# A change to a kernel

A Trainium2 kernel in raw Bass for eight cores. Each change is traced through the code before it is run; then its result is given, and at the end why.

## The inputs

From the reference program:

~~~python
kernel_name = 'mk_recurrent_d1_jaxref_2048_9c1908'
def setup_inputs(seed: int = 0):
    np.random.seed(seed)
    _w = jnp.asarray
    def _L0_attn_setup():
        import jax, jax.numpy as jnp
        import numpy as np
        B, T, FEATS, HEAD = (2, 2048, 2048, 16)
        DIM_HEAD = FEATS // HEAD
        EPS = float(jnp.finfo(jnp.float32).eps)
        def _rms_norm(u, g):
            return u * jax.lax.rsqrt(jnp.mean(u * u, axis=-1, keepdims=True) + EPS) * g
        key = jax.random.key(seed)
        kx, kw = jax.random.split(key)
        x = jax.random.normal(kx, (B, T, FEATS), dtype=jnp.float32)
        W = jax.random.normal(kw, (FEATS, FEATS), dtype=jnp.float32) / np.sqrt(FEATS)
        g1 = jnp.ones((DIM_HEAD,), dtype=jnp.float32)
        g2 = jnp.ones((DIM_HEAD,), dtype=jnp.float32)
        g3 = jnp.ones((DIM_HEAD,), dtype=jnp.float32)
        return {'x': x, 'W': W, 'g1': g1, 'g2': g2, 'g3': g3}
    _L0_attn_in = _L0_attn_setup()
    def _L0_ffn_setup():
        import jax, jax.numpy as jnp
        import numpy as np
        HIDDEN = 2048
        INTER = 8192
        B, S = (4, 1024)
        def _qmatmul(x, w_int8, scale):
            y = jnp.einsum('bsh,ho->bso', x, w_int8.astype(x.dtype))
            return y * scale
        key = jax.random.key(seed)
        ks = jax.random.split(key, 7)
        x = jax.random.normal(ks[0], (B, S, HIDDEN), dtype=jnp.float32)
        w_gate = jax.random.randint(ks[1], (HIDDEN, INTER), -128, 128, dtype=jnp.int32).astype(jnp.int8)
        w_up = jax.random.randint(ks[2], (HIDDEN, INTER), -128, 128, dtype=jnp.int32).astype(jnp.int8)
        w_down = jax.random.randint(ks[3], (INTER, HIDDEN), -128, 128, dtype=jnp.int32).astype(jnp.int8)
        s_gate = jax.random.uniform(ks[4], (INTER,), dtype=jnp.float32) * 0.02 + 0.001
        s_up = jax.random.uniform(ks[5], (INTER,), dtype=jnp.float32) * 0.02 + 0.001
        s_down = jax.random.uniform(ks[6], (HIDDEN,), dtype=jnp.float32) * 0.02 + 0.001
        return {'x': x, 'w_gate': w_gate, 'w_up': w_up, 'w_down': w_down, 's_gate': s_gate, 's_up': s_up, 's_down': s_down}
    _L0_ffn_in = _L0_ffn_setup()
    _d = {
        "L0_attn_x": _L0_attn_in["x"],
        "L0_attn_W": _L0_attn_in["W"],
        "L0_attn_g1": _L0_attn_in["g1"],
        "L0_attn_g2": _L0_attn_in["g2"],
        "L0_attn_g3": _L0_attn_in["g3"],
        "L0_ffn_w_gate": _L0_ffn_in["w_gate"],
        "L0_ffn_w_up": _L0_ffn_in["w_up"],
        "L0_ffn_w_down": _L0_ffn_in["w_down"],
        "L0_ffn_s_gate": _L0_ffn_in["s_gate"],
        "L0_ffn_s_up": _L0_ffn_in["s_up"],
        "L0_ffn_s_down": _L0_ffn_in["s_down"],
    }
    _x0 = _d["L0_attn_x"]
    _d["L0_attn_x"] = jax.random.normal(jax.random.fold_in(jax.random.key(seed), 1), (4, 2048, 2048), dtype=_x0.dtype)
    del _x0
    return _d
~~~

## The kernel

This version passes the check below. Parts that the changes do not touch are left out, as marked.

~~~python
import numpy as np
import ml_dtypes
import concourse.bass as bass
import concourse.mybir as mybir
from concourse.bass_utils import run_bass_kernel_spmd
from contextlib import ExitStack
F32 = mybir.dt.float32
BF16 = mybir.dt.bfloat16
I8 = mybir.dt.int8
AF = mybir.ActivationFunctionType
AX = mybir.AxisListType
ALU = mybir.AluOpType
KB = 1024
NTB = 16
NH = 16
NT = 2048
NC = 2048
ITOT = 8192
SEMAPHORES = (
    "ident_in", "small_in", "consts_set", "gq_set",
    "x_in0", "x_in1", "x_in2", "x_in3", "x_in4", "xT_in0", "xT_in1",
    "first_in0", "first_in1", "first_gate", "first_up", "first_tanh", "first_gated", "first_fused",
    "ln_part", "ln_mean", "ln_set", "ln_rstd", "xn_set", "xn_turned", "xnT_set", "xnT_copied",
    "w_done", "w_sq", "w_red", "w_rs", "rn_set",
    "shift_max", "shift_set",
    "rnT_in0", "rnT_in1", "rnTq_set", "att_done", "exp_done",
    "cs_done", "cs_copied", "s_all", "rs_set", "sel_set", "f_high", "f_set", "f_turned", "frow_set", "f_spread", "fbc_set", "z_set", "y_done", "y_set",
    "early_gate", "early_up", "early_tanh", "early_gated", "early_fused",
    "s_done", "s_staged", "s_out0", "s_out1",
    "sd_in", "gu_done", "silu_set", "fuse_set",
    "dn_group", "dn_done", "dn_scaled", "dn_silu", "dn_gated", "dn_out",
)
def build():
    nc = bass.Bass("TRN2", target_bir_lowering=False)
    x_in = nc.dram_tensor("x_in", [NT, NC], F32, kind="ExternalInput")
    wt_in = nc.dram_tensor("wt_in", [NC, NC], F32, kind="ExternalInput")
    ws_in = nc.dram_tensor("ws_in", [NC, NC], F32, kind="ExternalInput")
    g1_in = nc.dram_tensor("g1_in", [128, 1], F32, kind="ExternalInput")
    g2_in = nc.dram_tensor("g2_in", [128, 1], F32, kind="ExternalInput")
    g3_in = nc.dram_tensor("g3_in", [128, 1], F32, kind="ExternalInput")
    wgu_in = nc.dram_tensor("wgu_in", [64, 128, 2, 16, 128], I8, kind="ExternalInput")
    wd_in = nc.dram_tensor("wd_in", [64, 128, 4, 512], I8, kind="ExternalInput")
    sg_in = nc.dram_tensor("sg_in", [128, 64], F32, kind="ExternalInput")
    su_in = nc.dram_tensor("su_in", [128, 64], F32, kind="ExternalInput")
    sd_in = nc.dram_tensor("sd_in", [1, NC], F32, kind="ExternalInput")
    id_in = nc.dram_tensor("id_in", [128, 128], BF16, kind="ExternalInput")
    out_hbm = nc.dram_tensor("out", [1024, NC], F32, kind="ExternalOutput")
    s_dram = nc.dram_tensor("s_dram", [1024, NC], BF16, kind="Internal")
    base = (nc.sbuf_base + 31) & ~31
    def sb(name, shape, dtype, off):
        return nc.alloc_sbuf_tensor_at(name, shape, dtype, offset=base + off)
    xnT_lo = sb("xnT_lo", [128, 16, 1024], BF16, 0)
    rn = sb("rn", [128, 16, 2048], BF16, 32 * KB)
    whT = sb("whT", [128, 16, 2048], BF16, 96 * KB)
    E = sb("E", [128, 24, 1024], BF16, 96 * KB)
    fuse_a = sb("fuse_a", [128, 4, 1024], BF16, 192 * KB)
    fuse_b = sb("fuse_b", [128, 2, 1024], BF16, 203 * KB)
    fuse_c = sb("fuse_c", [128, 2, 1024], BF16, 156 * KB)
    fuse_d = sb("fuse_d", [128, 56, 1024], BF16, 32 * KB)
    fuse_e = sb("fuse_e", [128, 1024], BF16, 150 * KB)
    wgu_first = [sb(f"wgu_first{i}", [128, 2, 16, 128], BF16, 80 * KB + i * 8 * KB)
                 for i in range(2)]
    wgu = [sb(f"wgu{i}", [128, 2, 16, 128], BF16, 160 * KB + i * 8 * KB) for i in range(4)]
    wdb = [sb(f"wdb{i}", [128, 4, 512], BF16, 160 * KB + i * 4 * KB) for i in range(8)]
    silu_t = [sb(f"silu_t{i}", [128, 512], F32, 144 * KB + 2 * KB * i) for i in range(2)]
    sd_bc = sb("sd_bc", [128, 2048], F32, 0)
# ... lines 67 to 69 left out
    dsl = [sb(f"dsl{i}", [128, 512], F32, 24 * KB + i * 2 * KB) for i in range(2)]
    outs_t = [sb(f"outs_t{i}", [128, 512], F32, o * KB) for i, o in enumerate((28, 30, 144, 146))]
    x_t = [sb(f"x_t{i}", [128, 2048], F32, o)
           for i, o in enumerate((160 * KB, 168 * KB, 192 * KB, 32 * KB))]
    xn_t = [sb(f"xn_t{i}", [128, 2048], BF16, 176 * KB + i * 4 * KB) for i in range(2)]
    xnT_t = [sb(f"xnT_t{i}", [128, 16, 128], BF16, 184 * KB + i * 4 * KB) for i in range(2)]
    rnT = [sb(f"rnT{i}", [128, 16, 128], BF16, 160 * KB + i * 4 * KB) for i in range(2)]
    rnTq = [sb(f"rnTq{i}", [128, 16, 128], BF16, 168 * KB + i * 4 * KB) for i in range(2)]
    f_bc = sb("f_bc", [128, 1024], F32, 144 * KB)
    sel = sb("sel", [16, 8, 128], BF16, 148 * KB)
    early_e = sb("early_e", [128, 512], F32, 152 * KB)
    early_g = sb("early_g", [128, 512], F32, 154 * KB)
    ws = [sb(f"ws{i}", [128, 2048], BF16, o * KB) for i, o in enumerate(
        (160, 164, 168, 172, 128, 132, 136, 140, 104))]
    w_sq = [sb(f"w_sq{i}", [128, 512], F32, 203 * KB + i * 2 * KB) for i in range(2)]
    s_stage = [sb(f"s_stage{i}", [128, 2048], BF16, 96 * KB + i * 4 * KB) for i in range(2)]
    sml = 200 * KB
    gv = sb("gv", [128, 4], F32, sml + 64)
    ln_part = [sb(f"ln_part{i}", [128, 4, 6], F32, sml + 640 + 128 * i) for i in range(2)]
    ln_mv = [sb(f"ln_mv{i}", [128, 2], F32, sml + 96 + 32 * i) for i in range(2)]
    ln_sb = [sb(f"ln_sb{i}", [128, 2], F32, sml + 160 + 448 * i) for i in range(2)]
    S1 = [sb(f"S1_{i}", [128, 16], F32, sml + 192 + 64 * i) for i in range(2)]
    S2 = [sb(f"S2_{i}", [128, 16], F32, sml + 320 + 64 * i) for i in range(2)]
    Sc = sb("Sc", [128, 16], F32, sml + 448)
    rS = [sb(f"rS{i}", [128, 16], F32, sml + o) for i, o in enumerate((512, 2880))]
    f_hl = sb("f_hl", [128, 16], BF16, sml + 2944)
    shift = sb("shift", [128, 2], F32, sml + 576)
    ones_c = sb("ones_c", [128, 1], BF16, sml)
    eps = sb("eps", [128, 2], F32, sml + 32)
    rmsS = [sb(f"rmsS{i}", [128, 4], F32, sml + 896 + 32 * i) for i in range(2)]
    rsv = [sb(f"rsv{i}", [128, 8], F32, sml + 960 + 32 * i) for i in range(2)]
    sgv = sb("sgv", [128, 64], F32, sml + 1024)
    suv = sb("suv", [128, 64], F32, sml + 1280)
    ident = sb("ident", [128, 128], BF16, sml + 1536)
    gr1 = sb("gr1", [128, 128], F32, sml + 1792)
    hsg = sb("hsg", [128, 16], F32, sml + 2816)
    hgu = sb("hgu", [128, 16], F32, sml + 2976)
    frow = sb("frow", [16, 128], BF16, sml + 1792)
    gr2 = sb("gr2", [128, 128], F32, sml + 2304)
    with ExitStack() as ctx:
        PS = ctx.enter_context(nc.psum_tensor("PS", [128, 4096], F32))
        sem = {n: ctx.enter_context(nc.semaphore(n)) for n in SEMAPHORES}
        x_ld = [sem["x_in0"], sem["x_in1"], sem["x_in2"], sem["x_in3"]]
        xT_ld = [sem["xT_in0"], sem["xT_in1"]]
        wt_ld = [ctx.enter_context(nc.semaphore(f"wt_in{i}")) for i in range(8)]
        ws_ld = [ctx.enter_context(nc.semaphore(f"ws_in{i}")) for i in range(16)]
        wgu_ld = [ctx.enter_context(nc.semaphore(f"wgu_in{i}")) for i in range(4)]
        wd_ld = [ctx.enter_context(nc.semaphore(f"wd_in{i}")) for i in range(8)]
        xr_ld = [ctx.enter_context(nc.semaphore(f"xr_in{i}")) for i in range(4)]
        sb_ld = [ctx.enter_context(nc.semaphore(f"sb_in{i}")) for i in range(4)]
        o_st = [ctx.enter_context(nc.semaphore(f"out_st{i}")) for i in range(4)]
        rnT_ld = [sem["rnT_in0"], sem["rnT_in1"]]
        s_st = [sem["s_out0"], sem["s_out1"]]
        block = ctx.enter_context(nc.Block())
        UNITS = ([(tb, q) for q in range(4) for tb in range(4)]
                 + [(tb, q) for tb in range(4, 14) for q in range(4)]
                 + [(14, 0), (14, 1), (15, 0), (15, 1), (14, 2), (14, 3), (15, 2), (15, 3)])
        def unit_bank(i):
            return 512 * ((i + 2) % 6)
        def x_place(tb):
            return tb if tb < 4 else tb % 2
        def x_landed(tb):
            return 16 if tb < 4 else 16 * ((tb - 4) // 2 + 2)
        def last_unit(tb):
            return max(i for i, (tile, q) in enumerate(UNITS) if tile == tb)
        def turn_bank(tb, grp):
            return (2 + 4 * (tb == 1) + grp) % 8
        SLOTS = 24
        def row_block(row):
            return (row + 8) % 16
        def slot_of(s):
            if s < 16:
                return 8 + s // 2, 8 * (s % 2)
            return s - 16, 0
        def e_slot(h, row):
            return (16 * h + row) % 24
        EARLY = 20
        Y_SLOT = (8, 9, 10, 11, 12, 13, 14, 15, 16, 17, 19, 20, 22, 23)
        FILL = (1, 1, 3, 1, 3, 3, 3, 3, 2, 2, 2, 2, 1, 1, 1, 1, 1, 1, 0, 0, 0, 0, 0, 0)
        FILL_0 = (8,) * 2 + (4,) * 15 + (3, 2, 3, 3, 2, 3, 4)
        SUMS = {17: (0,), 18: (1, 2), 19: (3,), 20: (4,), 21: (5, 6), 22: (7,)}
        def unit_in(h):
            return h + 2
        def U(e):
            return (1, 3)[e] if e < 2 else e + 2
        LATE = EARLY + 2
        def wgu_place(blk):
            return 2 + blk % 2 if blk < 11 else blk % 4
        def wgu_loads(blk):
            return sum(wgu_place(b) == wgu_place(blk) for b in range(blk + 1))
        def fuse_at(blk):
            if blk < 4:
                return fuse_a[:, blk, :]
            if blk < 6:
                return fuse_b[:, blk - 4, :]
            if blk < 8:
                return fuse_c[:, blk - 6, :]
            if blk == 10:
                return fuse_e[:, :]
            return fuse_d[:, {8: 1, 9: 3, 11: 0, 12: 2}.get(blk, blk - 9), :]
        def early_bank(e):
            return 512 * {0: 6, 2: 6, 18: 0}.get(e, 4)
        def late_bank(u):
            return 1024 * ((u - LATE) % 4)
        def down_bank(rt):
            return 512 * ((rt + 4) % 8)
        WS_ORDER = tuple(range(1, 16)) + (0,)
        def ws_half(fc, half):
            if 1 <= fc < 7 or fc == 15:
                return rn[:, 2 * min(fc, 7) + half, 1024:2048]
            return ws[fc - 7 if fc else 8][:, 1024 * half:1024 * (half + 1)]
        @block.tensor
        def pe(t):
            t.wait_ge(sem["ident_in"], 16)
            def turn_xn(tb, grp):
                t.wait_ge(sem["xn_set"], tb + 1)
                if tb >= 2:
                    t.wait_ge(sem["xnT_set"], 4 * (tb - 2) + grp + 1)
                ofs = 512 * turn_bank(tb, grp)
                for kk in range(4):
                    k = grp * 4 + kk
                    mm = t.matmul(
                        PS[:, ofs + kk * 128:ofs + (kk + 1) * 128],
                        xn_t[tb % 2][:, 128 * k:128 * (k + 1)], ident[:, :],
                        start=True, stop=True)
                mm.then_inc(sem["xn_turned"], 1)
            def first_matmuls(b, up, half):
                ofs = 512 * ((6 + 2 * b + up) % 8) + 256 * half
                for k in range(16):
# ... lines 199 to 206 left out
                if half:
                    mm.then_inc(sem["first_up" if up else "first_gate"], 1)
            for tb in range(2):
                for grp in range(4):
# ... lines 211 to 223 left out
            for i, (tb, q) in enumerate(UNITS):
# ... lines 225 to 231 left out
                for k in range(16):
# ... lines 233 to 236 left out
                    mm = t.matmul(PS[:, pofs:pofs + 512], lhsT,
                                  whT[:, k, 512 * q:512 * (q + 1)],
                                  start=(k == 0), stop=(k == 15))
                mm.then_inc(sem["w_done"], 1)
            def y_matmul(h, m):
                row, n = divmod(m, 2)
                if n == 0:
                    t.wait_ge(sem["z_set"], 16 * h + row + 1)
                if m == 0:
                    t.wait_ge(sem["fbc_set"], h + 1)
                mm = t.matmul(PS[:, 3072 + 512 * n:3584 + 512 * n],
                              rn[:, h, 128 * row_block(row):128 * (row_block(row) + 1)],
                              E[:, e_slot(h, row), 512 * n:512 * (n + 1)],
                              start=(row == 0), stop=(row == 15))
                if m == 31:
                    mm.then_inc(sem["y_done"], 1)
            def early_matmul(e, m):
                blk, half = divmod(U(e), 2)
                up, k = divmod(m, 16)
                pofs = early_bank(e) + 512 * up
                if m == 0:
                    t.wait_ge(wgu_ld[wgu_place(blk)], 16 * wgu_loads(blk))
                    if e == 0:
                        t.wait_ge(sem["first_fused"], 2)
                    elif e == 1:
                        t.wait_ge(sem["rn_set"], 64)
                    elif e == 2:
                        t.wait_ge(sem["early_fused"], 1)
                    elif e <= 17:
                        t.wait_ge(sem["cs_copied"], e - 2)
                    elif e == 19:
                        t.wait_ge(sem["cs_copied"], NH)
                elif m == 16:
                    if 3 <= e <= 17:
                        t.wait_ge(sem["frow_set"], e - 2)
                    elif e == 19:
                        t.wait_ge(sem["frow_set"], NH)
                mm = t.matmul(PS[:, pofs:pofs + 512], wgu[wgu_place(blk)][:, up, k, :],
                              xnT_lo[:, k, 512 * half:512 * (half + 1)],
                              start=(k == 0), stop=(k == 15))
                if m == 15:
                    mm.then_inc(sem["early_gate"], 1)
                elif m == 31:
                    mm.then_inc(sem["early_up"], 1)
            def y_row(h, row):
                for n in range(2):
                    y_matmul(h, 2 * row + n)
            def turn_f(h):
                t.wait_ge(sem["f_set"], h + 1)
                t.wait_ge(sem["early_fused"], h + 3)
                t.matmul(PS[0:16, 2560:2688], f_hl[:, :], ident[:, :],
                         start=True, stop=True).then_inc(sem["f_turned"], 1)
            def spread_f(h):
                t.wait_ge(sem["frow_set"], h + 1)
                if h >= 1:
                    t.wait_ge(sem["y_set"], h)
                else:
                    t.wait_ge(sem["sel_set"], 1)
                for jb in range(8):
                    mm = t.matmul(PS[:, 3072 + 128 * jb:3072 + 128 * (jb + 1)], sel[:, jb, :],
                                  frow[:, :], start=True, stop=True)
                mm.then_inc(sem["f_spread"], 1)
            t.wait_ge(sem["consts_set"], 3)
            for h in range(NH):
                t.wait_ge(sem["rnTq_set"], h + 1)
                fill = 0
                for s in range(SLOTS):
                    if h == 0 and s < 2:
                        t.wait_ge(sem["rn_set"], 60 + 2 * s)
                    if SLOTS * h + s >= 2:
                        t.wait_ge(sem["exp_done"], SLOTS * h + s - 1)
                    rb, first = slot_of(s)
                    for n in range(2):
                        mm = t.matmul(
                            PS[:, 1024 * (s % 2) + 512 * n:1024 * (s % 2) + 512 * (n + 1)],
                            rnTq[h % 2][:, rb, :],
                            rnT[h % 2][:, first + 4 * n:first + 4 * (n + 1), :],
                            start=True, stop=True)
                    mm.then_inc(sem["att_done"], 1)
                    if h >= 1:
                        if h >= 2 and s < 2:
                            y_row(h - 2, 14 + s)
                        if s == 2:
                            turn_f(h - 1)
                        elif s == 3:
                            spread_f(h - 1)
# ... lines 323 to 325 left out
                        if s in Y_SLOT:
                            y_row(h - 1, Y_SLOT.index(s))
                    else:
                        for m in range(fill, fill + FILL_0[s]):
                            early_matmul(m // 32, m % 32)
                        fill += FILL_0[s]
                    if s == 17:
                        t.wait_ge(sem["early_gated"], unit_in(h) + 1 if h >= 1 else 2)
                    for jb in SUMS.get(s, ()):
                        for row in range(8):
                            mm = t.matmul(PS[:, 2048 + jb:2049 + jb],
                                          E[:, e_slot(h, row), 128 * jb:128 * (jb + 1)],
                                          ones_c[:, :], start=(row == 0), stop=(row == 7))
                        if jb == 7:
                            mm.then_inc(sem["cs_done"], 1)
            y_row(NH - 2, 14)
            y_row(NH - 2, 15)
            t.wait_ge(sem["exp_done"], SLOTS * NH - 1)
            for m in range(32):
                if m == 4:
                    turn_f(NH - 1)
                elif m == 12:
                    spread_f(NH - 1)
                early_matmul(18, m)
            for row in range(2):
                y_row(NH - 1, row)
            t.wait_ge(sem["exp_done"], SLOTS * NH)
            for m in range(32):
                early_matmul(19, m)
# ... lines 355 to 357 left out
            for tb, part in ([(0, WS_ORDER[:14]), (1, WS_ORDER[:14]), (0, WS_ORDER[14:]),
                              (1, WS_ORDER[14:])] + [(tb, WS_ORDER) for tb in range(2, 8)]):
                pofs = (tb % 2) * 2048
                if tb == 1:
                    t.wait_ge(sem["early_fused"], EARLY)
                    t.wait_ge(sem["y_set"], NH)
                elif tb >= 2:
                    t.wait_ge(sem["s_staged"], tb - 1)
                for fc in part:
                    if tb == 0:
                        if 2 <= fc <= 11:
                            y_row(NH - 1, 4 + fc)
                        t.wait_ge(ws_ld[fc], 32)
                    lhsT = rn[:, fc, 128 * tb:128 * (tb + 1)]
                    for n in range(4):
                        mm = t.matmul(
                            PS[:, pofs + 512 * n:pofs + 512 * (n + 1)],
                            lhsT, ws_half(fc, n // 2)[:, 512 * (n % 2):512 * (n % 2 + 1)],
                            start=(fc == 1), stop=(fc == 0))
                    if fc == 0:
                        mm.then_inc(sem["s_done"], 1)
            for u in range(LATE, 128):
                blk, half = divmod(u, 2)
                pg = late_bank(u)
                w = wgu[wgu_place(blk)]
                if half == 0:
                    t.wait_ge(wgu_ld[wgu_place(blk)], 16 * wgu_loads(blk))
                if u == LATE:
# ... lines 386 to 389 left out
                    t.wait_ge(sem["fuse_set"], u - LATE - 3)
# ... lines 391 to 394 left out
                for k in range(16):
                    mm = t.matmul(PS[:, pg + 512:pg + 1024], w[:, 1, k, :],
                                  xnT_lo[:, k, 512 * half:512 * (half + 1)],
                                  start=(k == 0), stop=(k == 15))
                mm.then_inc(sem["gu_done"], 1)
            for oc in range(4):
                for q in range(12):
                    grp = 16 * oc + q
                    t.wait_ge(wd_ld[grp % 8], 16 * (grp // 8 + 1))
                    for rt in range(8):
                        if grp == 0:
                            t.wait_ge(sem["fuse_set"], 125 - LATE + rt // 2)
# ... lines 407 to 413 left out
                        if rt == 7:
                            mm.then_inc(sem["dn_group"], 1)
                for rt in range(8):
                    for q in range(12, 16):
# ... lines 418 to 421 left out
                                t.wait_ge(sem["fuse_set"], 128 - LATE)
# ... lines 423 to 427 left out
                        if q == 15:
                            mm.then_inc(sem["dn_done"], 1)
                        elif rt == 7:
                            mm.then_inc(sem["dn_group"], 1)
        @block.vector
        def dve(v):
            def gains():
# ... lines 435 to 446 left out
                v.tensor_scalar(shift[:, 0:1], shift[:, 0:1], -(128.0 ** 0.5), 64.0,
                                ALU.mult, ALU.add).then_inc(sem["shift_set"], 1)
                v.wait_ge(sem["shift_set"], 1)
                v.tensor_scalar_min(shift[:, 1:2], shift[:, 0:1], 0.0).then_inc(sem["shift_set"], 1)
                v.tensor_scalar_mul(hsg[:, :], sgv[:, 0:16], 0.5).then_inc(sem["gq_set"], 1)
                v.wait_ge(sem["gq_set"], 3)
                v.tensor_mul(hgu[:, :], hsg[:, :], suv[:, 0:16]).then_inc(sem["gq_set"], 1)
            def stats(tb):
                for c in range(4):
# ... lines 456 to 468 left out
            def copy_xnT(tb, grp):
                ofs = 512 * turn_bank(tb, grp)
                v.wait_ge(sem["xn_turned"], 4 * tb + grp + 1)
                v.tensor_copy(xnT_lo[:, 4 * grp:4 * (grp + 1), 128 * tb:128 * (tb + 1)],
                              PS[:, ofs:ofs + 512]).then_inc(sem["xnT_set"], 1)
            def first_gate(b):
                ofs = 512 * ((6 + 2 * b) % 8)
                v.wait_ge(sem["first_tanh"], b + 1)
                if b:
                    v.wait_ge(sem["first_fused"], b)
                v.scalar_tensor_tensor(
                    w_sq[1][:, :], w_sq[0][:, :], 1.0, PS[:, ofs:ofs + 512],
                    ALU.add, ALU.mult).then_inc(sem["first_gated"], 1)
            def first_product(b):
                ofs = 512 * ((7 + 2 * b) % 8)
                v.wait_ge(sem["first_gated"], b + 1)
                v.wait_ge(sem["first_up"], b + 1)
                v.scalar_tensor_tensor(
                    fuse_at(b)[:, 0:512], PS[:, ofs:ofs + 512],
                    hgu[:, b:b + 1], w_sq[1][:, :],
                    ALU.mult, ALU.mult).then_inc(sem["first_fused"], 1)
            def sums(i):
                v.wait_ge(sem["w_sq"], i + 1)
                v.reduce_sum(rmsS[i % 2][:, :],
                             bass.AP(w_sq[i % 2], 0, [[512, 128], [128, 4], [1, 128]]),
                             axis=AX.X).then_inc(sem["w_red"], 1)
            def norm(i):
                tb, q = UNITS[i]
                v.wait_ge(sem["w_rs"], 2 * i + 2)
                v.tensor_tensor(
                    bass.AP(rn, 4 * q * 2048 + tb * 128, [[32768, 128], [2048, 4], [1, 128]]),
                    bass.AP(PS, unit_bank(i), [[4096, 128], [128, 4], [1, 128]]),
                    bass.AP(rsv[i % 2], 0, [[8, 128], [1, 4], [0, 128]]),
                    ALU.mult).then_inc(sem["rn_set"], 1)
# ... lines 503 to 513 left out
            for b in range(2):
                first_gate(b)
                first_product(b)
            def turned_and_scaled(h):
                v.wait_ge(rnT_ld[h % 2], 16 * (h // 2 + 1))
                v.tensor_scalar_mul(rnTq[h % 2][:, :, :], rnT[h % 2][:, :, :],
                                    gv[:, 2:3]).then_inc(sem["rnTq_set"], 1)
            def row_sums(h):
                v.wait_ge(sem["exp_done"], SLOTS * (h + 1))
                v.wait_ge(sem["cs_copied"], h + 1)
                v.tensor_add(Sc[:, :], S1[h % 2][:, :], S2[h % 2][:, :]).then_inc(sem["s_all"], 1)
                v.wait_ge(sem["s_all"], h + 1)
                v.reciprocal(rS[h % 2][:, :], Sc[:, :]).then_inc(sem["rs_set"], 1)
                v.wait_ge(sem["rs_set"], h + 1)
                if h >= 1:
                    v.wait_ge(sem["f_turned"], h)
                v.tensor_copy(f_hl[:, 0:8], rS[h % 2][:, 0:8]).then_inc(sem["f_high"], 1)
                v.wait_ge(sem["f_high"], h + 1)
                v.tensor_sub(f_hl[:, 8:16], rS[h % 2][:, 0:8],
                             f_hl[:, 0:8]).then_inc(sem["f_set"], 1)
            def rows_of_f(h):
                v.wait_ge(sem["f_turned"], h + 1)
                if h >= 1:
                    v.wait_ge(sem["f_spread"], h)
                v.tensor_copy(frow[:, :], PS[0:16, 2560:2688]).then_inc(sem["frow_set"], 1)
            def keep_f(h):
                v.wait_ge(sem["f_spread"], h + 1)
                if h >= 1:
                    v.wait_ge(sem["z_set"], 16 * h)
                v.tensor_copy(f_bc[:, :], PS[:, 3072:4096]).then_inc(sem["fbc_set"], 1)
            def scale_row(h, row):
                if row == 0:
                    v.wait_ge(sem["fbc_set"], h + 1)
                rb = row_block(row)
                v.scalar_tensor_tensor(
                    E[:, e_slot(h, row), :], f_bc[:, :], rS[h % 2][:, rb:rb + 1],
                    E[:, e_slot(h, row), :], ALU.add, ALU.mult).then_inc(sem["z_set"], 1)
            def result(h):
                v.wait_ge(sem["y_done"], h + 1)
                v.tensor_scalar_mul(rn[:, h, 0:1024], PS[:, 3072:4096],
                                    gv[:, 3:4]).then_inc(sem["y_set"], 1)
            def early_gate(e):
                pofs = early_bank(e)
                v.wait_ge(sem["early_tanh"], e + 1)
                if e >= 1:
                    v.wait_ge(sem["early_fused"], e)
                v.scalar_tensor_tensor(
                    early_g[:, :], early_e[:, :], 1.0, PS[:, pofs:pofs + 512],
                    ALU.add, ALU.mult).then_inc(sem["early_gated"], 1)
            def early_product(e):
                blk, half = divmod(U(e), 2)
                pofs = early_bank(e) + 512
                v.wait_ge(sem["early_gated"], e + 1)
                v.wait_ge(sem["early_up"], e + 1)
                v.scalar_tensor_tensor(
                    fuse_at(blk)[:, 512 * half:512 * (half + 1)], PS[:, pofs:pofs + 512],
                    hgu[:, blk:blk + 1], early_g[:, :],
                    ALU.mult, ALU.mult).then_inc(sem["early_fused"], 1)
# ... lines 572 to 580 left out
            v.tensor_tensor(sel[:, :, :], bass.AP(ident, 0, [[128, 16], [1, 8], [0, 128]]),
                            bass.AP(ident, 8, [[128, 16], [1, 8], [0, 128]]),
                            ALU.add).then_inc(sem["sel_set"], 1)
            for h in range(NH):
                if h >= 1:
# ... lines 586 to 595 left out
                else:
                    early_gate(0)
                    early_product(0)
                if h + 1 < NH:
                    if h >= 1:
                        v.wait_ge(sem["att_done"], SLOTS * h)
                    turned_and_scaled(h + 1)
                if h >= 1:
                    for row in range(10, 12):
                        scale_row(h - 1, row)
                    early_product(unit_in(h))
                    for row in range(12, 15):
                        scale_row(h - 1, row)
                else:
                    early_gate(1)
                    early_product(1)
                    early_gate(2)
                v.wait_ge(sem["cs_done"], h + 1)
                v.tensor_copy(S2[h % 2][:, 0:8], PS[:, 2048:2056]).then_inc(sem["cs_copied"], 1)
                if h >= 1:
                    scale_row(h - 1, 15)
                else:
                    early_product(2)
            row_sums(NH - 1)
            result(NH - 2)
            rows_of_f(NH - 1)
            keep_f(NH - 1)
            for row in range(2):
                scale_row(NH - 1, row)
            for e in (18, 19):
                early_gate(e)
                early_product(e)
                for row in range(6 * (e - 18) + 2, 6 * (e - 17) + 2):
                    scale_row(NH - 1, row)
            for row in range(14, 16):
                scale_row(NH - 1, row)
            result(NH - 1)
            for tb in range(8):
                v.wait_ge(sem["s_done"], tb + 1)
                if tb >= 2:
                    v.wait_ge(s_st[tb % 2], 16 * (tb // 2))
                v.tensor_copy(s_stage[tb % 2][:, :],
                              PS[:, (tb % 2) * 2048:(tb % 2) * 2048 + 2048]).then_inc(sem["s_staged"], 1)
            for u in range(LATE, 128):
                blk, half = divmod(u, 2)
                pu = late_bank(u) + 512
                v.wait_ge(sem["gu_done"], u - LATE + 1)
                v.wait_ge(sem["silu_set"], u - LATE + 1)
                if u == 82:
                    v.wait_ge(s_st[0], 64)
                    v.wait_ge(s_st[1], 64)
                v.scalar_tensor_tensor(
                    fuse_at(blk)[:, 512 * half:512 * (half + 1)], PS[:, pu:pu + 512],
                    suv[:, blk:blk + 1], silu_t[u % 2][:, :],
                    ALU.mult, ALU.mult).then_inc(sem["fuse_set"], 1)
            v.wait_ge(sem["sd_in"], 16)
            def span(i):
                return (0, 512) if i < 31 else (256 * (i - 31), 256 * (i - 30))
            def scale_bank(i):
                oc, rt = divmod(min(i, 31), 8)
                a, b = span(i)
                v.wait_ge(sem["dn_done"], min(i, 31) + 1)
                if i >= 2:
                    v.wait_ge(sem["dn_out"], i - 1)
                v.tensor_tensor(dsc[i % 2][:, a:b], PS[:, down_bank(rt) + a:down_bank(rt) + b],
                                sd_bc[:, 512 * oc + a:512 * oc + b],
                                ALU.mult).then_inc(sem["dn_scaled"], 1)
            def gate_and_add(i):
# ... lines 664 to 673 left out
                v.tensor_tensor(outs_t[t4][:, a:b], dsc[i % 2][:, a:b], xr_t[t4][:, a:b],
                                ALU.add).then_inc(sem["dn_out"], 1)
            scale_bank(0)
            for i in range(33):
# ... lines 678 to 685 left out
        def act(s):
# ... lines 687 to 714 left out
            def root(i):
                s.wait_ge(sem["w_red"], i + 1)
                if i >= 2:
                    s.wait_ge(sem["rn_set"], i - 1)
                s.activation(rsv[i % 2][:, 0:4], rmsS[i % 2][:, :], AF.Ln, bias=eps[:, 1:2],
                             scale=1.0).then_inc(sem["w_rs"], 1)
                s.wait_ge(sem["w_rs"], 2 * i + 1)
                s.activation(rsv[i % 2][:, 0:4], rsv[i % 2][:, 0:4], AF.Exp, bias=0.0,
                             scale=-0.5).then_inc(sem["w_rs"], 1)
            def copy_xnT(tb, grp):
                ofs = 512 * turn_bank(tb, grp)
                s.wait_ge(sem["xn_turned"], 4 * tb + grp + 1)
                s.copy(xnT_lo[:, 4 * grp:4 * (grp + 1), 128 * tb:128 * (tb + 1)],
                       PS[:, ofs:ofs + 512]).then_inc(sem["xnT_copied"], 1)
# ... lines 729 to 744 left out
            for i in range(64):
# ... lines 746 to 753 left out
                if i >= 1:
                    root(i - 1)
                if i % 4 == 1 and 9 <= i < 57:
                    normalize((i - 9) // 4 + 4)
            s.wait_ge(sem["shift_set"], 2)
            def early_tanh(e):
                blk, pofs = U(e) // 2, early_bank(e)
                s.wait_ge(sem["early_gate"], e + 1)
                if e >= 1:
                    s.wait_ge(sem["early_gated"], e)
                s.activation(early_e[:, :], PS[:, pofs:pofs + 512], AF.Tanh, bias=0.0,
                             scale=hsg[:, blk:blk + 1]).then_inc(sem["early_tanh"], 1)
            for h in range(NH):
                for sl in range(SLOTS):
                    rb, first = slot_of(sl)
                    scores = PS[:, 1024 * (sl % 2):1024 * (sl % 2 + 1)]
                    s.wait_ge(sem["att_done"], SLOTS * h + sl + 1)
                    if first:
                        dst, total = scores, S2[h % 2][:, rb:rb + 1]
                    else:
                        dst, total = E[:, e_slot(h, (rb + 8) % 16), :], S1[h % 2][:, rb:rb + 1]
                    s.activation(dst, scores, AF.Exp, bias=shift[:, 1:2], scale=1.0,
                                 accum_out=total).then_inc(sem["exp_done"], 1)
                    if h == 0 and sl == 0:
                        root(63)
                    if h == 0 and sl in (2, 10, 18):
                        early_tanh(sl // 8)
                    elif h >= 1 and sl == 7:
                        early_tanh(unit_in(h))
            for e in range(18, EARLY):
# ... lines 784 to 789 left out
                    s.wait_ge(sem["fuse_set"], i - 1)
# ... lines 791 to 800 left out
        def sp_queue(y):
            def load_x(tb):
                y.dma_start(out=x_t[x_place(tb)][:, :],
                            in_=x_in[128 * tb:128 * (tb + 1), :]).then_inc(x_ld[x_place(tb)], 16)
# ... lines 805 to 824 left out
            def turn(h):
                y.dma_start_transpose(
                    out=rnT[h % 2][:, :, :], in_=rn[:, h, :]).then_inc(rnT_ld[h % 2], 16)
            turn(0)
            for h in range(1, NH):
# ... lines 830 to 841 left out
            def load_x_and_s(i):
                oc, rt = divmod(i, 8)
                y.dma_start(out=xr_t[i % 4][:, :],
                            in_=x_in[128 * rt:128 * (rt + 1),
                                     512 * oc:512 * (oc + 1)]).then_inc(xr_ld[i % 4], 16)
                y.dma_start(out=s_sb[i % 4][:, :],
                            in_=s_dram[128 * rt:128 * (rt + 1),
                                       512 * oc:512 * (oc + 1)]).then_inc(sb_ld[i % 4], 16)
# ... lines 850 to 859 left out
            for i in range(4):
                y.wait_ge(o_st[i], 128 if i < 3 else 144)
        @block.gpsimd
        def pool(g):
            g.memset(eps[:, 0:1], 1e-5).then_inc(sem["consts_set"], 1)
            g.memset(eps[:, 1:2], 1.1920928955078125e-07).then_inc(sem["consts_set"], 1)
            g.memset(ones_c[:, :], 1.0).then_inc(sem["consts_set"], 1)
            g.wait_ge(x_ld[1], 16)
            for b in range(2):
# ... lines 869 to 879 left out
            def load_wgu(blk):
                if blk >= 2:
                    g.wait_ge(wgu_ld[wgu_place(blk)], 16 * (wgu_loads(blk) - 1))
                g.dma_start(out=wgu[wgu_place(blk)][:, :, :, :],
                            in_=wgu_in[blk, :, :, :, :]).then_inc(wgu_ld[wgu_place(blk)], 16)
            def load_ws(fc):
                for half in range(2):
                    g.dma_start(out=ws_half(fc, half),
                                in_=ws_in[128 * fc:128 * (fc + 1),
                                          1024 * half:1024 * (half + 1)]).then_inc(ws_ld[fc], 16)
            g.wait_ge(xT_ld[1], 96)
            load_wgu(0)
            g.wait_ge(sem["att_done"], 1)
            load_wgu(1)
            g.wait_ge(sem["early_up"], 1)
            load_wgu(2)
            for i in range(7):
                g.wait_ge(sem["early_up"], 2 * i + 2)
                load_wgu(i + 3)
                g.wait_ge(sem["y_set"], 2 * i + 2)
                if i >= 1:
                    load_ws(i)
            g.wait_ge(sem["early_up"], 16)
            load_wgu(10)
            g.wait_ge(sem["att_done"], SLOTS * (NH - 1))
            load_ws(7)
            load_ws(9)
            g.wait_ge(sem["early_up"], 18)
            load_wgu(11)
            g.wait_ge(sem["att_done"], SLOTS * NH)
            load_ws(8)
            load_ws(10)
            g.wait_ge(sem["y_done"], NH - 1)
            for fc in range(11, 15):
                load_ws(fc)
            g.wait_ge(sem["y_done"], NH)
            load_ws(15)
            load_ws(0)
            g.wait_ge(sem["s_done"], 8)
            for blk in range(12, 64):
                if blk >= 15:
                    g.wait_ge(sem["gu_done"], 2 * (blk - 14))
                load_wgu(blk)
            for grp in range(64):
                if grp < 8:
                    g.wait_ge(sem["gu_done"], 2 * (50 + grp // 2))
                else:
                    seen = grp - 7
                    g.wait_ge(sem["dn_group"], seen - seen // 16)
# ... lines 929 to 934 left out
_NC_CACHE = {}
def _get_nc():
    if "nc" not in _NC_CACHE:
        _NC_CACHE["nc"] = build()
    return _NC_CACHE["nc"]
def kernel(L0_attn_x, L0_attn_W, L0_attn_g1, L0_attn_g2, L0_attn_g3,
# ... lines 941 to 943 left out
    W = np.ascontiguousarray(np.asarray(L0_attn_W, dtype=np.float32))
# ... lines 945 to 982 left out
~~~

## The check

Each version is built for the chip and then run in the instruction-level simulator with its race detector on. The run must end, and the outputs must be finite and agree with the reference within bounds. A version can fail by a data race, a semaphore race, a deadlock, NaN or inf, wrong values, a read of memory that it has not written, or a refusal by the build. The simulator fills memory that was never written with NaN and refuses most reads of bytes that still belong to an earlier tile. The race detector takes semaphore waits and drains, with what follows from them, as order. Queue order serves between TensorE's matmuls and transposes, except in the row-tile case below; on another engine it does not order a compute instruction's write after an earlier compute instruction's read, whatever the distance. It also counts as data races, when nothing orders them, two engines on one PSUM bank and 32-partition quadrant, reads included; two matmuls from different row tiles of one tiling mode into one bank and quadrant; and two Pool instructions in which different Q7 cores both read or both write the same 16 partitions, the cores being counted from each operand's start partition. A wait on an engine's compute instruction covers its earlier compute instructions. Most reads of SBUF or PSUM bytes last written under another tensor's name are refused, padding included.

## Change 1, to the kernel above

~~~diff
--- before.py
+++ after.py
@@ -24,7 +24,7 @@
     "w_done", "w_sq", "w_red", "w_rs", "rn_set",
     "shift_max", "shift_set",
     "rnT_in0", "rnT_in1", "rnTq_set", "att_done", "exp_done",
-    "cs_done", "cs_copied", "s_all", "rs_set", "sel_set", "f_high", "f_set", "f_turned", "frow_set", "f_spread", "fbc_set", "z_set", "y_done", "y_set",
+    "cs_done", "cs_kept", "cs_copied", "s_all", "rs_set", "sel_set", "f_high", "f_set", "f_turned", "frow_set", "f_spread", "fbc_set", "z_set", "y_done", "y_set",
     "early_gate", "early_up", "early_tanh", "early_gated", "early_fused",
     "s_done", "s_staged", "s_out0", "s_out1",
     "sd_in", "gu_done", "silu_set", "fuse_set",
@@ -54,7 +54,8 @@
     whT = sb("whT", [128, 16, 2048], BF16, 96 * KB)
     E = sb("E", [128, 24, 1024], BF16, 96 * KB)
     fuse_a = sb("fuse_a", [128, 4, 1024], BF16, 192 * KB)
-    fuse_b = sb("fuse_b", [128, 2, 1024], BF16, 203 * KB)
+    fuse_b = sb("fuse_b", [128, 2, 1024], BF16, 202 * KB + 864)
+    XS = sb("XS", [128, 2560], BF16, 202 * KB + 864)
     fuse_c = sb("fuse_c", [128, 2, 1024], BF16, 156 * KB)
     fuse_d = sb("fuse_d", [128, 56, 1024], BF16, 32 * KB)
     fuse_e = sb("fuse_e", [128, 1024], BF16, 150 * KB)
@@ -91,8 +92,8 @@
     S1 = [sb(f"S1_{i}", [128, 16], F32, sml + 192 + 64 * i) for i in range(2)]
     S2 = [sb(f"S2_{i}", [128, 16], F32, sml + 320 + 64 * i) for i in range(2)]
     Sc = sb("Sc", [128, 16], F32, sml + 448)
-    rS = [sb(f"rS{i}", [128, 16], F32, sml + o) for i, o in enumerate((512, 2880))]
-    f_hl = sb("f_hl", [128, 16], BF16, sml + 2944)
+    rS = [sb(f"rS{i}", [128, 16], F32, sml + o) for i, o in enumerate((512, 2432))]
+    f_hl = sb("f_hl", [128, 16], BF16, sml + 2304)
     shift = sb("shift", [128, 2], F32, sml + 576)
     ones_c = sb("ones_c", [128, 1], BF16, sml)
     eps = sb("eps", [128, 2], F32, sml + 32)
@@ -103,7 +104,7 @@
     ident = sb("ident", [128, 128], BF16, sml + 1536)
     gr1 = sb("gr1", [128, 128], F32, sml + 1792)
     hsg = sb("hsg", [128, 16], F32, sml + 2816)
-    hgu = sb("hgu", [128, 16], F32, sml + 2976)
+    hgu = sb("hgu", [128, 16], F32, sml + 2560)
     frow = sb("frow", [16, 128], BF16, sml + 1792)
     gr2 = sb("gr2", [128, 128], F32, sml + 2304)
     with ExitStack() as ctx:
@@ -141,13 +142,18 @@
             if s < 16:
                 return 8 + s // 2, 8 * (s % 2)
             return s - 16, 0
+        def column_blocks(s):
+            rb, first = slot_of(s)
+            if not first:
+                return (0, 4)
+            return (12, 8) if rb < 12 else (12,)
         def e_slot(h, row):
             return (16 * h + row) % 24
         EARLY = 20
         Y_SLOT = (8, 9, 10, 11, 12, 13, 14, 15, 16, 17, 19, 20, 22, 23)
         FILL = (1, 1, 3, 1, 3, 3, 3, 3, 2, 2, 2, 2, 1, 1, 1, 1, 1, 1, 0, 0, 0, 0, 0, 0)
         FILL_0 = (8,) * 2 + (4,) * 15 + (3, 2, 3, 3, 2, 3, 4)
-        SUMS = {17: (0,), 18: (1, 2), 19: (3,), 20: (4,), 21: (5, 6), 22: (7,)}
+        SUMS = {17: (8, 9, 10, 11), 18: (0, 1), 19: (2,), 20: (3, 4), 21: (5,), 22: (6, 7)}
         def unit_in(h):
             return h + 2
         def U(e):
@@ -161,21 +167,23 @@
             if blk < 4:
                 return fuse_a[:, blk, :]
             if blk < 6:
-                return fuse_b[:, blk - 4, :]
-            if blk < 8:
-                return fuse_c[:, blk - 6, :]
+                return fuse_c[:, blk - 4, :]
             if blk == 10:
                 return fuse_e[:, :]
-            return fuse_d[:, {8: 1, 9: 3, 11: 0, 12: 2}.get(blk, blk - 9), :]
+            if blk == 63:
+                return fuse_b[:, 0, :]
+            return fuse_d[:, {6: 5, 7: 7, 8: 1, 9: 3, 11: 0, 12: 2, 13: 4, 14: 6}.get(blk, blk - 7), :]
         def early_bank(e):
             return 512 * {0: 6, 2: 6, 18: 0}.get(e, 4)
         def late_bank(u):
             return 1024 * ((u - LATE) % 4)
         def down_bank(rt):
             return 512 * ((rt + 4) % 8)
-        WS_ORDER = tuple(range(1, 16)) + (0,)
+        WS_ORDER = tuple(range(2, 15)) + (1, 15, 0)
         def ws_half(fc, half):
-            if 1 <= fc < 7 or fc == 15:
+            if fc == 1:
+                return fuse_b[:, half, :]
+            if 2 <= fc < 7 or fc == 15:
                 return rn[:, 2 * min(fc, 7) + half, 1024:2048]
             return ws[fc - 7 if fc else 8][:, 1024 * half:1024 * (half + 1)]
         @block.tensor
@@ -263,8 +271,10 @@
                     elif e == 2:
                         t.wait_ge(sem["early_fused"], 1)
                     elif e <= 17:
+                        t.wait_ge(sem["cs_kept"], e - 2)
                         t.wait_ge(sem["cs_copied"], e - 2)
                     elif e == 19:
+                        t.wait_ge(sem["cs_kept"], NH)
                         t.wait_ge(sem["cs_copied"], NH)
                 elif m == 16:
                     if 3 <= e <= 17:
@@ -305,12 +315,11 @@
                         t.wait_ge(sem["rn_set"], 60 + 2 * s)
                     if SLOTS * h + s >= 2:
                         t.wait_ge(sem["exp_done"], SLOTS * h + s - 1)
-                    rb, first = slot_of(s)
-                    for n in range(2):
+                    rb = slot_of(s)[0]
+                    for n, cb in enumerate(column_blocks(s)):
                         mm = t.matmul(
                             PS[:, 1024 * (s % 2) + 512 * n:1024 * (s % 2) + 512 * (n + 1)],
-                            rnTq[h % 2][:, rb, :],
-                            rnT[h % 2][:, first + 4 * n:first + 4 * (n + 1), :],
+                            rnTq[h % 2][:, rb, :], rnT[h % 2][:, cb:cb + 4, :],
                             start=True, stop=True)
                     mm.then_inc(sem["att_done"], 1)
                     if h >= 1:
@@ -332,10 +341,15 @@
                     if s == 17:
                         t.wait_ge(sem["early_gated"], unit_in(h) + 1 if h >= 1 else 2)
                     for jb in SUMS.get(s, ()):
-                        for row in range(8):
-                            mm = t.matmul(PS[:, 2048 + jb:2049 + jb],
-                                          E[:, e_slot(h, row), 128 * jb:128 * (jb + 1)],
-                                          ones_c[:, :], start=(row == 0), stop=(row == 7))
+                        if jb < 8:
+                            parts = [E[:, e_slot(h, row), 128 * jb:128 * (jb + 1)]
+                                     for row in range(8)]
+                        else:
+                            parts = [XS[:, 512 * row + 128 * (jb - 8):512 * row + 128 * (jb - 7)]
+                                     for row in range(4)]
+                        for i, part in enumerate(parts):
+                            mm = t.matmul(PS[:, 2048 + jb:2049 + jb], part, ones_c[:, :],
+                                          start=(i == 0), stop=(i == len(parts) - 1))
                         if jb == 7:
                             mm.then_inc(sem["cs_done"], 1)
             y_row(NH - 2, 14)
@@ -373,7 +387,7 @@
                         mm = t.matmul(
                             PS[:, pofs + 512 * n:pofs + 512 * (n + 1)],
                             lhsT, ws_half(fc, n // 2)[:, 512 * (n % 2):512 * (n % 2 + 1)],
-                            start=(fc == 1), stop=(fc == 0))
+                            start=(fc == WS_ORDER[0]), stop=(fc == 0))
                     if fc == 0:
                         mm.then_inc(sem["s_done"], 1)
             for u in range(LATE, 128):
@@ -520,6 +534,7 @@
                                     gv[:, 2:3]).then_inc(sem["rnTq_set"], 1)
             def row_sums(h):
                 v.wait_ge(sem["exp_done"], SLOTS * (h + 1))
+                v.wait_ge(sem["cs_kept"], h + 1)
                 v.wait_ge(sem["cs_copied"], h + 1)
                 v.tensor_add(Sc[:, :], S1[h % 2][:, :], S2[h % 2][:, :]).then_inc(sem["s_all"], 1)
                 v.wait_ge(sem["s_all"], h + 1)
@@ -611,7 +626,9 @@
                     early_product(1)
                     early_gate(2)
                 v.wait_ge(sem["cs_done"], h + 1)
-                v.tensor_copy(S2[h % 2][:, 0:8], PS[:, 2048:2056]).then_inc(sem["cs_copied"], 1)
+                v.tensor_copy(S2[h % 2][:, 0:8], PS[:, 2048:2056]).then_inc(sem["cs_kept"], 1)
+                v.tensor_tensor(S2[h % 2][:, 12:16], PS[:, 2056:2060], S2[h % 2][:, 12:16],
+                                ALU.add).then_inc(sem["cs_copied"], 1)
                 if h >= 1:
                     scale_row(h - 1, 15)
                 else:
@@ -641,7 +658,7 @@
                 pu = late_bank(u) + 512
                 v.wait_ge(sem["gu_done"], u - LATE + 1)
                 v.wait_ge(sem["silu_set"], u - LATE + 1)
-                if u == 82:
+                if u == 78:
                     v.wait_ge(s_st[0], 64)
                     v.wait_ge(s_st[1], 64)
                 v.scalar_tensor_tensor(
@@ -769,7 +786,14 @@
                     scores = PS[:, 1024 * (sl % 2):1024 * (sl % 2 + 1)]
                     s.wait_ge(sem["att_done"], SLOTS * h + sl + 1)
                     if first:
-                        dst, total = scores, S2[h % 2][:, rb:rb + 1]
+                        total = S2[h % 2][:, rb:rb + 1]
+                        if h >= 1 and sl == 1:
+                            s.wait_ge(sem["cs_done"], h)
+                        if rb < 12:
+                            dst = XS[:, 512 * (rb - 8):512 * (rb - 8) + 1024]
+                        else:
+                            scores = PS[:, 1024 * (sl % 2):1024 * (sl % 2) + 512]
+                            dst = scores
                     else:
                         dst, total = E[:, e_slot(h, (rb + 8) % 16), :], S1[h % 2][:, rb:rb + 1]
                     s.activation(dst, scores, AF.Exp, bias=shift[:, 1:2], scale=1.0,
@@ -897,7 +921,7 @@
                 g.wait_ge(sem["early_up"], 2 * i + 2)
                 load_wgu(i + 3)
                 g.wait_ge(sem["y_set"], 2 * i + 2)
-                if i >= 1:
+                if i >= 2:
                     load_ws(i)
             g.wait_ge(sem["early_up"], 16)
             load_wgu(10)
@@ -909,6 +933,8 @@
             g.wait_ge(sem["att_done"], SLOTS * NH)
             load_ws(8)
             load_ws(10)
+            g.wait_ge(sem["cs_done"], NH)
+            load_ws(1)
             g.wait_ge(sem["y_done"], NH - 1)
             for fc in range(11, 15):
                 load_ws(fc)
~~~

### Trace

**Step 1. Hunks in order.**
- `SEMAPHORES` gains `cs_kept`.
- `fuse_b` moves to 202 KB + 864. New `XS` [128, 2560] BF16 starts at the same offset.
- `rS[1]`, `f_hl` and `hgu` move to sml + 2432, 2304 and 2560, under `gr2`.
- `column_blocks` is added and `SUMS` reordered, with columns 8 to 11 added.
- `fuse_at` remaps blocks 4 to 7, 14 and up, and 63. `WS_ORDER` and `ws_half(1)` change.
- PE: waits on `cs_kept`, score matmuls by `column_blocks`, sums over `XS`, new `start` condition.
- DVE: `cs_kept` wait in `row_sums`, a second instruction adding PS 2056:2060 into `S2[12:16]`, and 82 becomes 78.
- ACT: slots with `first` write `XS` or half a score region, with a `cs_done` wait.
- Pool: `load_ws(1)` moves after `cs_done` 16.

**Step 2. Bytes.** sml = 204800. `hsg` is sml + 2816 to 2880. `XS` starts at 206848 + 864 = 207712 = sml + 2912 and ends at 212832. `w_sq` covers 207872 to 211968, so the top rises by 864. With 224 − 16 = 208 KiB = 212992 usable, 160 bytes remain for `base`. `nc.sbuf_base` is not printed, so a small risk stays. Inside `gr2` (2304 to 2816): `f_hl` 2304 to 2336, `rS[1]` 2432 to 2496, `hgu` 2560 to 2624, all disjoint.

**Step 3. Is `gr2` dead when `hgu` is written?** The write follows `v.wait_ge(sem["shift_set"], 1)` and `gq_set` 3 on DVE. Any DVE read of `gr2` that feeds `shift` is covered by the first wait. The reading lines of gains are left out. `f_hl` and `rS[1]` are written much later.

**Step 4. Does the arithmetic hold?** Scores are symmetric. For rb 8 to 11 the odd slots 1, 3, 5, 7 compute blocks (12, 8), so `accum_out` gives the full sum over blocks 8 to 15. For rb 12 to 15 (slots 9, 11, 13, 15) only blocks 12 to 15 are computed, and `scores` is cut to 512. The missing blocks 8 to 11 are, by symmetry, column sums of rows 8 to 11 over blocks 12 to 15.
`XS` writes: rb 8 at 0:1024, rb 9 at 512:1536, rb 10 at 1024:2048, rb 11 at 1536:2560. Each later row overwrites the previous row's blocks 8 to 11 and leaves its blocks 12 to 15 at 512*row. The sums read `512 * row + 128 * (jb - 8)`, row 0 to 3, which is that data. jb 8 to 11 land in PS 2056:2060 and go to `S2[12:16]`. Values agree.

**Step 5. Are the overlapping `XS` writes ordered?** ACT slot 3 waits for `att_done` 24h + 4. PE before slot 3 waits for `exp_done` 24h + 2, which is slot 1 complete. The same chain holds for 5 and 7.

**Step 6. `XS` against `w_sq` at head 0.** Slot 0 writes E, then `root(63)` waits for `w_red` 64, the last DVE read of `w_sq`. That read itself followed the last square. Slot 1 comes after, so this is ordered. The `first_gate` reads of `w_sq` precede the `w_red` increments only if the left-out lines run the norm loop later; the printed order puts them before the sums, and 572 to 580 are unseen.

**Step 7. `XS` reads by PE.** At s = 17 PE has waited for `exp_done` 24h + 16, slots 0 to 15, so slots 1 to 7 are done. For the next head, slot 1 has `s.wait_ge(sem["cs_done"], h)`. `cs_done` reaches h at s = 22 of head h−1, which follows the reads and needs nothing from head h. Neither a race nor a cycle appears.

**Step 8. Bank 4.** The order is 8..11, 0, 1, ..., 7. Each group closes before the next opens, so a start clearing the bank's bits leaves finished data alone. jb 7 is last and carries `cs_done`. At s = 17 the wait on `early_gated` still frees bank 4. After DVE's two reads, PE's next bank 4 gate (e = 3 to 17) waits for `cs_kept` and `cs_copied` e − 2. e = 18 uses banks 0 and 1; e = 19 waits for 16 of both.

**Step 9. The added DVE instruction.** It has one PSUM input and one SBUF input, fp32 output in SBUF, which the Trainium skill's PSUM page permits (at most one tensor from PSUM). ACT's `S2[12:16]` came from slots 9 to 15. `cs_done` follows PE's wait for `exp_done` 24h + 21, so they are visible. `row_sums` waits for both semaphores. ACT's reuse of `S2[h%2]` at head h follows `rnTq_set` h + 1, which DVE issues in iteration h−1 after `row_sums(h-2)` if the unseen 586 to 595 hold it there.

**Step 10. `fuse_at` places.** Indices of `fuse_d`: 11→0, 8→1, 12→2, 9→3, 13→4, 6→5, 14→6, 7→7, then 15→8 up to 62→55. All 56 are used once; 63 is in `fuse_b`. Could 6 and 7 hit live `rn`? Index 5 is `rn[:, 2, 1024:]`, index 7 is `rn[:, 3, 1024:]`. They are written at e = 10 to 13 (heads 8 to 11), after DVE waited `y_done` for heads 2 and 3. The old `ws_half(1)` there is gone, the S phase reads only columns below 1024, and `ws_half(2)` starts at head 4. Blocks 4 and 5 take `fuse_c` (156 to 160 KB) at e = 6 to 9, over dead `whT`. Blocks 13 and 14 overwrite `rn` first halves only after `gu_done`, behind the S matmuls.

**Step 11. `s_stage`.** 96 KB is index 32, and 32 + 7 = 39, u = 78. The changed constant matches exactly; one block too late would race the stores.

**Step 12. `fuse_b` as ws.** `load_ws(1)` fills it under the name `fuse_b` after `cs_done` 16, so all PE reads of `XS` and, through `exp_done`, ACT's writes are done. PE waits for `ws_ld[1]` 32. Block 63 is written at u = 126 and 127, after `gu_done` covers the S reads.

**Step 13. `WS_ORDER`.** 2..14, 1, 15, 0 has 16 entries. [:14] holds 2..14 and 1; [14:] holds 15 and 0. Start is at 2 and stop at 0. With tb 0, fc 2 to 11 issue y rows 6 to 15, in order as before. Can Pool block? `cs_done` 16 comes in head 15, before the S phase; `load_ws(11)` waits only for `y_done` 15; `load_ws(15)` waits for `y_done` 16, which fc 11 raises. ws 2 to 10 are loaded earlier. No cycle.

**Step 14. Weighing.** No printed line shows a fault. Left-over doubts are `base` against 160 bytes, and the unseen lines of gains and 67 to 69. The riskiest new access is ACT's `XS` write over `w_sq` and over the previous head's `XS`. It is closed by `root(63)`'s `w_red` wait and by `s.wait_ge(sem["cs_done"], h)`. The forecast is a pass.

Verdict before the run: it passes the check (chance of passing: 86 in 100).

### Result

The version passed the check. It also gave the right result on a Trainium2 chip.

## Why change 1 passed

A near version failed with a data race:

~~~text
RaceCondition: Single-core race (core 0)
WRITE(fuse_d_51) without proper synchronization with prior op READ(s_stage0_113) that updates s_out0 to 64, but this WRITE only waited on s_out0 >= 48. The prior op is SDMA packets on HWDGE queue of SP (qSPDynamicHW) engines 0,1,2,3,4,5,6,7,8,9,10,11,12,13,14,15 (#51 on engine 0).
Prior Instruction I-15807 :  SP DMACopy out=[dt.bfloat16@s_dram_set+1572864:[[2048, 128], [1, 2048]]] in=[dt.bfloat16@s_stage0_113_set:[[2048, 128], [1, 2048]]] queue=qSPDynamicHW mode=Copy oob_is_err=True cce_op=AluOpType.bypass single_packet=False ant_dge_precooked=True  update:S[s_out0]+=16
[cut]
~~~

From that version to this one:

~~~diff
--- before.py
+++ after.py
@@ -659,5 +659,5 @@
                 v.wait_ge(sem["gu_done"], u - LATE + 1)
                 v.wait_ge(sem["silu_set"], u - LATE + 1)
-                if u == 82:
+                if u == 78:
                     v.wait_ge(s_st[0], 64)
                     v.wait_ge(s_st[1], 64)
~~~

The easiest break lies where fused results overwrite the staging tiles of the earlier store. `s_stage[0]` and `s_stage[1]` occupy 96 to 104 KB. `fuse_d` starts at 32 KB with 2 KB per index, so indices 32 to 35 are those bytes. The old map `blk - 9` reached index 32 at block 41, u = 82. The new map `blk - 7` reaches it at block 39, u = 78. DVE's waits on `s_st[0]` and `s_st[1]` for 64 therefore stand at `if u == 78:`, before the first such write.

The near version kept 82. Its message has a `fuse_d` write against the SP queue's read of `s_stage0`, with only `s_out0 >= 48` waited. 48 is DVE's wait at tb = 6, `16 * (tb // 2)`. The named DMA writes `s_dram` from element 1572864 = 768 · 2048, the tb = 6 block, and raises `s_out0` to 64. That last store was unordered with the write. By the DMA skill page, only the full semaphore count shows that a DMA is finished. In the base kernel, 82 matched its own map.

The trace in hindsight. The forecast was right. Step 11 decided it: index 32 is block 39, u = 78, and a later wait would race the stores, which the near version's message shows. Step 2's open door, 160 bytes left for `base`, is settled by the build and the run. Step 3 (readers of `gr2`), step 6 (place of the norm loop), step 9 (`row_sums(h-2)` before `rnTq_set`) and step 10 (the calls of `result`) rested on left-out lines. The clean run reports no fault at those places.

To carry over. When a change remaps blocks onto a buffer that overlays DMA staging tiles, recompute the first unit that writes those bytes and check that the wait for the last store's full semaphore count stands at that unit or earlier.
